# A change to a kernel

A Trainium2 kernel in raw Bass. Each change is traced through the code before it is run; then its result is given, and at the end why.

## The inputs

From the reference program:

~~~python
kernel_name = 'mk_prb_d1_jaxref_r8_d7edf2'
_drawn_inputs = setup_inputs
def setup_inputs(seed: int=0):
    np.random.seed(seed)
    _w = jnp.asarray
    def _L0_attn_setup():
        import jax, jax.numpy as jnp
        import numpy as np
        B, S, E, H = (2, 256, 256, 16)
        D = E // H
        NEG = -1e+30
        def alibi_slopes(n_heads):
            return jnp.asarray(2.0 ** (-8.0 * np.arange(1, n_heads + 1) / n_heads), dtype=jnp.float32)
        key = jax.random.key(seed)
        ks = jax.random.split(key, 5)
        sc = 0.02
        return {'x': jax.random.normal(ks[0], (B, S, E), dtype=jnp.float32), 'Wq': jax.random.normal(ks[1], (E, E), dtype=jnp.float32) * sc, 'Wk': jax.random.normal(ks[2], (E, E), dtype=jnp.float32) * sc, 'Wv': jax.random.normal(ks[3], (E, E), dtype=jnp.float32) * sc, 'Wo': jax.random.normal(ks[4], (E, E), dtype=jnp.float32) * sc, 'bo': jnp.zeros((E,), dtype=jnp.float32)}
    _L0_attn_in = _L0_attn_setup()
    def _L0_ffn_setup():
        import jax, jax.numpy as jnp
        import numpy as np
        TOP_K = 2
        key = jax.random.key(seed)
        ks = jax.random.split(key, 4)
        G, S, F, E, H = (4, 256, 256, 8, 256)
        return {'x': jax.random.normal(ks[0], (G, S, F), dtype=jnp.float32), 'router_logits': jax.random.normal(ks[1], (F, E), dtype=jnp.float32) * 0.02, 'gating_einsum': jax.random.normal(ks[2], (E, 2, H, F), dtype=jnp.float32) * 0.02, 'linear': jax.random.normal(ks[3], (E, H, F), dtype=jnp.float32) * 0.02, 'per_expert_scale': jnp.ones((E,), dtype=jnp.float32), 'router_scale': jnp.ones((F,), dtype=jnp.float32)}
    _L0_ffn_in = _L0_ffn_setup()
    _d = {'L0_attn_x': _L0_attn_in['x'], 'L0_attn_Wq': _L0_attn_in['Wq'], 'L0_attn_Wk': _L0_attn_in['Wk'], 'L0_attn_Wv': _L0_attn_in['Wv'], 'L0_attn_Wo': _L0_attn_in['Wo'], 'L0_attn_bo': _L0_attn_in['bo'], 'L0_ffn_router_logits': _L0_ffn_in['router_logits'], 'L0_ffn_gating_einsum': _L0_ffn_in['gating_einsum'], 'L0_ffn_linear': _L0_ffn_in['linear'], 'L0_ffn_per_expert_scale': _L0_ffn_in['per_expert_scale'], 'L0_ffn_router_scale': _L0_ffn_in['router_scale']}
    _x0 = _d['L0_attn_x']
    _d['L0_attn_x'] = jax.random.normal(jax.random.fold_in(jax.random.key(seed), 1), (4, 1024, 256), dtype=_x0.dtype)
    del _x0
    return _d
def setup_inputs(seed=0):
    import zlib
    import numpy as np
    out = dict(_drawn_inputs(seed))
    spreads = {'L0_attn_bo': (0.0, 0.1),
     'L0_ffn_per_expert_scale': (1.0, 0.6),
     'L0_ffn_router_scale': (1.0, 0.6)}
    factors = {'L0_attn_Wq': 8.0,
     'L0_attn_Wk': 8.0,
     'L0_attn_Wv': 3.573,
     'L0_attn_Wo': 3.581,
     'L0_ffn_router_logits': 5.078,
     'L0_ffn_gating_einsum': 4.379,
     'L0_ffn_linear': 4.382}
    for name, (base, spread) in spreads.items():
        noise = np.random.default_rng([zlib.crc32(name.encode()), seed]).standard_normal(out[name].shape)
        drawn = base * np.exp(spread * noise) if base else spread * noise
        out[name] = jnp.asarray(drawn.astype(out[name].dtype))
    for name, factor in factors.items():
        out[name] = (out[name] * factor).astype(out[name].dtype)
    return out
~~~

## The kernel

This version passes the check below. Parts that the changes do not touch are left out, as marked.

~~~python
from contextlib import ExitStack
import concourse.bass as bass
from concourse import mybir
import numpy as np
P = 128
F32 = mybir.dt.float32
BF16 = mybir.dt.bfloat16
I32 = mybir.dt.int32
U32 = mybir.dt.uint32
U16 = mybir.dt.uint16
ALU = mybir.AluOpType
ACT = mybir.ActivationFunctionType
AX_X = mybir.AxisListType.X
ds = bass.ds
B, S, D = 4, 1024, 256
NH, HD = 16, 16
TOK = B * S
NT = TOK // P
DH = D // P
NQ = NH // 4
NE, HID = 8, 256
CH = 512
NC = TOK // CH
NST = 2 * TOK // P + NE
LN_EPS, RMS_EPS = 1e-5, 1e-6
NEG = -1e30
KT = S // P
# ... lines 28 to 30 left out
R_MAX = R_ALIBI + 6
ROWS = R_MAX + 3
VW = HD + 1
# ... lines 34 to 48 left out
PRING = 3
ITEMS = [(h, qt) for h in range(4) for qt in (7, 0, 6, 1, 5, 2, 4, 3)]
NI = len(ITEMS) + 1
# ... lines 52 to 54 left out
def slot_items():
    ahead1 = [(1, k) for k in range(LEAD, NI)]
    ahead2 = [(2, k) for k in range(LEAD)]
    out, done = [], 0
    for s in range(SLOTS):
        if s < FIRST_PART:
            upto = (s + 1) * len(ahead1) // FIRST_PART
            out.append(ahead1[done:upto])
            done = upto
# ... lines 64 to 69 left out
def project(nc, ins, scratch, keep):
    with ExitStack() as ctx:
        sb = lambda name, shape, dt=F32: ctx.enter_context(nc.sbuf_tensor(name, shape, dt))
        ps = lambda name, shape: ctx.enter_context(nc.psum_tensor(name, shape, F32))
        sem = lambda name: ctx.enter_context(nc.semaphore(name))
# ... lines 75 to 77 left out
        ident, mhalf = keep["ident"], keep["mhalf"]
        x_in = sb("x_in", [P, 2, 4, D])
# ... lines 80 to 89 left out
        zeros = sb("zeros", [P, 2048])
# ... lines 91 to 119 left out
        block = ctx.enter_context(nc.Block())
        RING = 2
# ... lines 122 to 127 left out
        x_rows = ins["x"].rearrange("(c t p) d -> c p t d", c=NC, p=P)
# ... lines 129 to 131 left out
        def _(sp):
# ... lines 133 to 171 left out
        def _(pool):
# ... lines 173 to 194 left out
            def body(c, par, nxt, i):
                if nxt:
                    rstds(c + 1, 1 - par)
                for q in range(NQ):
                    pool.wait_ge(p2_ready, 4 * c + q + 1)
                    pool.tensor_tensor(parts[:, q, 2], rest[:, q % 2], parts[:, q, 1], ALU.subtract).then_inc(p3_ready, 1)
            chunks(pool, body)
        @block.vector
        def _(dve):
            dve.sem_inc(rest_ready, RING)
            dve.wait_ge(weights_in, 64)
            for dh in range(DH):
                last = dve.tensor_scalar(w_vr[:, dh, D:D + NE], w_vr[:, dh, D:D + NE], rscale[:, dh:dh + 1], None, ALU.mult)
            last.then_inc(rweight_set, 1)
            def normalise(c, par, i):
                dve.wait_ge(x_loaded[par], 16 * (i + 1))
                for t in range(4):
                    last = dve.bn_stats(stats[:, par, t], x_in[:, par, t])
# ... lines 213 to 215 left out
                for t in range(4):
                    last = dve.bn_aggr(mv[:, par, t], stats[:, par, t])
# ... lines 218 to 221 left out
                for t in range(4):
                    last = dve.tensor_scalar(xn[:, par, t], x_in[:, par, t], mv[:, par, t, 0:1],
# ... lines 224 to 230 left out
            def body(c, par, nxt, i):
                if nxt:
                    normalise(c + 1, 1 - par, i + par)
                for q in range(NQ):
                    n = 4 * c + q
                    dve.wait_ge(p1_ready, n + 1)
                    dve.wait_ge(p3_ready, n + 1)
                    dve.tensor_tensor(rest[:, q % 2], qkpsum[:, q % 2], parts[:, q, 0], ALU.subtract).then_inc(rest_ready, 1)
                    dve.wait_ge(rest_ready, n + 1 + RING)
                    dve.tensor_copy(parts[:, q, 1], rest[:, q % 2]).then_inc(p2_ready, 1)
                if nxt:
                    evacuate(c + 1, 1 - par)
            chunks(dve, body)
        @block.scalar
        def _(act):
# ... lines 246 to 251 left out
            def body(c, par, nxt, i):
# ... lines 253 to 268 left out
        def _(pe):
            pe.wait_ge(const_set, 2)
            def transposes(c, par):
                pe.wait_ge(xn_ready, c + 1)
                for dh in range(DH):
                    for t in range(4):
                        last = pe.transpose(tpsum[:, dh, t * P:(t + 1) * P], xn[:, par, t, dh * P:(dh + 1) * P], ident[:, :])
# ... lines 276 to 279 left out
            def body(c, par, nxt, i):
                pe.wait_ge(xT0_ready, c + 1)
                pe.wait_ge(xT1_ready, c + 1)
                for q in range(NQ):
                    pe.wait_ge(rest_ready, 4 * c + q + 1)
                    for dh in range(DH):
                        last = pe.matmul(qkpsum[:, q % 2], w_qk[:, dh, q], xT[:, par, dh], start=dh == 0, stop=dh == DH - 1)
                    last.then_inc(qk_ready, 1)
                if nxt:
                    transposes(c + 1, 1 - par)
                for t in range(4):
                    pe.wait_ge(v_taken, 4 * c + t + 1)
                    for dh in range(DH):
                        last = pe.matmul(vpsum[:, t % 2, 0:D + NE], xT[:, par, dh, t * P:(t + 1) * P], w_vr[:, dh],
                                         start=dh == 0, stop=dh == DH - 1)
                    last.then_inc(v_ready, 1)
            chunks(pe, body)
def route(nc, ins, scratch, keep):
    with ExitStack() as ctx:
        sb = lambda name, shape, dt=F32: ctx.enter_context(nc.sbuf_tensor(name, shape, dt))
        sem = lambda name: ctx.enter_context(nc.semaphore(name))
# ... lines 301 to 317 left out
        both = sb("both", E3, BF16)
# ... lines 319 to 321 left out
        total, total_i = sb("total", [P, NE]), sb("total_i", [P, NE], I32)
# ... lines 323 to 337 left out
        block = ctx.enter_context(nc.Block())
        per_expert = lambda a: a.rearrange("p (t a) -> p t a", a=1).to_broadcast(E3)
        @block.sync
        def _(sp):
            sp.dma_start(escale[:, :], ins["expert_scale"].partition_broadcast(P)).then_inc(scale_in, 16)
            sp.wait_ge(scale_in, 16)
        @block.gpsimd
        def _(pool):
            pool.tensor_scalar(msqe[:, :], keep["msq"][:, :], RMS_EPS, None, ALU.add).then_inc(pool_step, 1)
            pool.wait_ge(pool_step, 1)
            pool.tensor_tensor(rms[:, :], msqe[:, :], keep["mhalf"][:, 0:NT], ALU.pow).then_inc(rms_ready, 1)
            pool.iota(rank_of[:, :], pattern=[[-1, NE]], base=NE, channel_multiplier=0, allow_small_or_imprecise_dtypes=True).then_inc(pool_set, 1)
            pool.iota(tile_no[:, :, :], pattern=[[1, NST], [0, NE]], base=0, channel_multiplier=0, allow_small_or_imprecise_dtypes=True).then_inc(pool_set, 1)
# ... lines 351 to 360 left out
            pool.affine_select(out=mask[:, :], in_=mask[:, :], compare_op=ALU.is_ge, fill=NEG,
                               base=S - P, pattern=[[-1, S]], channel_multiplier=1).then_inc(pool_set, 1)
        @block.tensor
        def _(pe):
            pe.wait_ge(pool_set, 5)
            pe.wait_ge(both_ready, 1)
            rhs = both[:, :, :].rearrange("p t e -> p (t e)")
            pe.matmul(counts[:, 0, 0:NT * NE], tri[:, :], rhs, start=True, stop=True)
            pe.matmul(counts[:, 1, 0:NT * NE], ones[:, :], rhs, start=True, stop=True).then_inc(counted, 1)
        @block.scalar
        def _(act):
            act.wait_ge(shifted, 1)
            act.activation(expd[:, :, :], expd[:, :, :], ACT.Exp).then_inc(exp_ready, 1)
        @block.vector
        def _(dve):
# ... lines 376 to 399 left out
            dve.tensor_tensor(both[:, :, :], chosen[0][:, :, :], chosen[1][:, :, :], ALU.add).then_inc(both_ready, 1)
# ... lines 401 to 416 left out
                then(dve.tensor_tensor(keep["weight"][:, k], sk[:, :], pk[k][:, :], ALU.mult))
# ... lines 418 to 435 left out
                then(dve.tensor_copy(keep["slot"][:, k], slot_f[:, :]))
            then(dve.tensor_tensor(past[:, :, :], tile_no[:, :, :], ends[0:1, :].rearrange("p (a e) -> p a e", a=1).to_broadcast([1, NST, NE]), ALU.is_ge))
            then(dve.tensor_reduce(tile_f[:, :], past[:, :, :], AX_X, ALU.add))
            dve.tensor_scalar(keep["tile_expert"][:, :], tile_f[:, :], float(NE - 1), None, ALU.min).then_inc(routed, 1)
            dve.wait_ge(routed, 1)
def attend(nc, ins, scratch, keep):
    with ExitStack() as ctx:
        sb = lambda name, shape, dt=F32: ctx.enter_context(nc.sbuf_tensor(name, shape, dt))
        sem = lambda name: ctx.enter_context(nc.semaphore(name))
# ... lines 445 to 453 left out
        slots = sb("slots", [P, 2, 2, 2], I32)
        mpsum = ctx.enter_context(nc.psum_tensor("mpsum", [P, 2, S], F32))
        spsum = ctx.enter_context(nc.psum_tensor("spsum", [P, 2, CH], F32))
        cpsum = ctx.enter_context(nc.psum_tensor("cpsum", [P, 2, CH], F32))
# ... lines 458 to 474 left out
        block = ctx.enter_context(nc.Block())
        RING = 2
        def wait_apart(eng, sem, value):
            eng.wait_ge(sem, value)
            eng.sem_inc(passed, 1)
# ... lines 480 to 489 left out
        def _(sp):
            for q in range(NQ):
                sp.dma_start(qs[q][R_ALIBI:R_MAX, :, :], ins["c_q"][q]).then_inc(const_in, 16)
                sp.dma_start(ks[q][R_ALIBI:ROWS, :, :], ins["c_k"]).then_inc(const_in, 16)
            def load(b, hq):
                parts_of = scratch["qk"][hq]
                for r in range(len(Q_PART)):
                    for side, dst, part in ((0, qs[hq], Q_PART[r]), (1, ks[hq], K_PART[r])):
                        src = parts_of[part, 4 * HD * side:4 * HD * (side + 1), ds(S * b, S)]
                        sp.dma_start(dst[HD * r:HD * (r + 1), :, :], src.rearrange("(h d) t -> d h t", d=HD)).then_inc(stack_in[hq], 16)
                sp.dma_start(vs[hq][:, :, :, :].rearrange("p t h w -> p t (h w)"),
                             scratch["v"][hq][ds(S * b, S), :].rearrange("(t p) w -> p t w", p=P)).then_inc(v_in[hq], 16)
# ... lines 502 to 505 left out
            def tile_rows(t, par):
                sp.dma_start(xrows[:, par], scratch["xn"].rearrange("(i p) d -> p i d", p=P)[:, ds(2 * t, 2), :]).then_inc(rows_in[par], 16)
                sp.dma_start(slots[:, par], keep["slot"][:, :, ds(2 * t, 2)]).then_inc(rows_in[par], 16)
# ... lines 509 to 513 left out
            def body(t, b, hq, has):
                par = hq % 2
                if has(3):
                    sp.wait_ge(pv_done, PRING + NU * t)
                    load(*quad(b, hq, 3))
                if has(1):
                    maxima_rows(t + 1, (hq + 1) % NQ)
                sp.wait_ge(rows_out[par], 64 * (2 * b + hq // 2 + 1))
                if has(2):
                    tile_rows(t + 2, par)
            steps(sp, body)
            for i in range(2):
                sp.wait_ge(rows_out[i], 64 * (B * NQ // 2))
        @block.gpsimd
        def _(pool):
            def body(t, b, hq, has):
                par = hq % 2
                wait_apart(pool, rows_in[par], 32 * (2 * b + hq // 2 + 1))
                for i in range(2):
                    for k in range(2):
                        pool.indirect_dma_start(scratch["xs"], bass.IndirectOffsetOnAxis(ap=slots[:, par, k, i:i + 1].bitcast(U32), axis=0),
                                                xrows[:, par, i, :], None).then_inc(rows_out[par], 16)
                for j in range(1, NU + 1):
                    if j == NU and not has(1):
                        continue
                    mask_unit(NU * t + j, j % NU)
            def mask_unit(n, u):
                if not DIAG[u]:
                    return
                wait_apart(pool, exp_done, 4 * n + 4 + RING)
# ... lines 544 to 550 left out
        def _(dve):
            dve.sem_inc(m_taken, RING)
            dve.memset(cpsum[:, :, :], 0.0).then_inc(cleared, 1)
            def item(t, hq, k):
                n = NI * t + k
                slot = (NI * hq + k) % RING
                dve.wait_ge(m_taken, n + 1)
                wait_apart(dve, m_ready, n + 1)
                if k < NI - 1:
                    h, qt = ITEMS[k]
                    w = (qt + 1) * P
                    last = dve.tensor_tensor_reduce(junk[:, slot, 0:w], mpsum[:, slot, 0:w], keep["mask"][:, S - w:S], 1.0, 3 * NEG,
                                                    ALU.add, ALU.max, maxima[:, hq % 2, h, qt:qt + 1])
                    last.then_inc(m_taken, 1)
                    return
                mT = mpsum[0:4 * KT, slot, 0:P]
                parts = mparts[:, hq % 2]
                dve.tensor_scalar(parts[:, 0], mT, -1.0, None, ALU.mult).then_inc(max_step, 1)
                dve.wait_ge(max_step, 3 * t + 1)
                dve.scalar_tensor_tensor(mrest[:, :], mT, -1.0, parts[:, 0], ALU.mult, ALU.subtract).then_inc(m_taken, 1)
                dve.wait_ge(m_taken, n + 1 + RING)
# ... lines 572 to 575 left out
                dve.sem_inc(max_split, 1)
# ... lines 577 to 580 left out
            def body(t, b, hq, has):
                for slot in SLOT_ITEMS:
                    for j, k in slot:
                        if has(j):
                            item(t + j, (hq + j) % NQ, k)
            steps(dve, body)
        @block.scalar
        def _(act):
            act.sem_inc(exp_done, RING)
            def exps(n, u, heads):
                for h in heads:
# ... lines 592 to 597 left out
            def body(t, b, hq, has):
                for u in range(1, NU):
                    exps(NU * t + u, u, range(4))
                if has(1):
                    exps(NU * t + NU, 0, range(4))
                act.wait_ge(pv_done, NU * t + NU + PRING)
                act.activation(keep["ctxT"][:, ds(t, 1), 0:CH].rearrange("p a c -> p (a c)"), cpsum[:, 0], ACT.Copy)
                act.activation(keep["ctxT"][:, ds(t, 1), CH:S].rearrange("p a c -> p (a c)"), cpsum[:, 1], ACT.Copy).then_inc(ctx_taken, 1)
            steps(act, body)
        @block.tensor
        def _(pe):
            pe.sem_inc(pv_done, PRING)
            pe.sem_inc(ctx_taken, 1)
            pe.wait_ge(cleared, 1)
            pe.wait_ge(const_in, 16 * 2 * NQ)
            def item(t, b, hq, k):
                n = NI * t + k
                slot = (NI * hq + k) % RING
# ... lines 616 to 618 left out
                if k < NI - 1:
                    h, qt = ITEMS[k]
                    w = (qt + 1) * P
                    for c in range(0, w, CH):
                        e = min(w, c + CH)
                        last = pe.matmul(mpsum[:, slot, c:e], qs[hq][0:R_MAX, h, qt * P:(qt + 1) * P], ks[hq][0:R_MAX, h, c:e],
                                         start=True, stop=True)
                    last.then_inc(m_ready, 1)
                else:
                    pe.wait_ge(m_taken, n + RING)
                    pe.transpose(mpsum[0:4 * KT, slot, 0:P], maxima[:, hq % 2].rearrange("p h q -> p (h q)"), keep["ident"][:, :]).then_inc(m_ready, 1)
            def scores(n, hq, u, h):
                m = 4 * n + h
                pe.wait_ge(exp_done, m + 1)
                for c, kt, q0, w in UNITS[u]:
                    last = pe.matmul(spsum[:, h % 2, c:c + w], ks[hq][:, h, kt * P:(kt + 1) * P], qs[hq][:, h, q0:q0 + w],
                                     start=True, stop=True)
                last.then_inc(s_ready, 1)
            def weighted(n, t, b, hq, u):
                pe.wait_ge(exp_done, 4 * n + 4 + RING)
# ... lines 639 to 643 left out
                for c, kt, q0, w in UNITS[u]:
                    half = q0 // CH
                    for h in range(4):
                        last = pe.matmul(cpsum[32 * h:32 * h + VW, half, q0 - half * CH:q0 - half * CH + w], vs[hq][:, kt, h], probs[:, u % PRING, h, c:c + w],
                                         start=kt == 0, stop=kt == (3 if half == 0 else 7), tile_position=(0, 32 * h), skip_group_check=True)
                last.then_inc(pv_done, 1)
# ... lines 650 to 656 left out
            def body(t, b, hq, has):
                for j in range(1, NU + 1):
                    u, n = j % NU, NU * t + j
                    b1, hq1 = quad(b, hq, 1) if j == NU else (b, hq)
                    for h in range(4):
                        if j < NU or has(1):
                            if u == 0 and h == 0:
                                pe.wait_ge(mrow_in[hq1], 48 * (b1 + 1))
                            scores(n, hq1, u, h)
                        for ahead, k in SLOT_ITEMS[4 * (j - 1) + h]:
                            if has(ahead):
                                item(t + ahead, *quad(b, hq, ahead), k)
                    weighted(n - 1, t, b, hq, j - 1)
            steps(pe, body)
def experts(nc, ins, scratch, keep):
    with ExitStack() as ctx:
        sb = lambda name, shape, dt=F32: ctx.enter_context(nc.sbuf_tensor(name, shape, dt))
        sem = lambda name: ctx.enter_context(nc.semaphore(name))
        w_gu = sb("w_gu", [P, NE * DH, 2 * HID])
        w_down = sb("w_down", [P, NE * DH, D])
        rows = sb("rows", [P, 2, D])
        xT = sb("xTs", [P, 2, DH, P])
        gate = sb("gate", [P, 2, HID])
        hid = sb("hid", [P, 2, HID])
        hT = sb("hT", [P, 2, DH, P])
        y = sb("y", [P, 2, D])
        tp = ctx.enter_context(nc.psum_tensor("tp", [P, 2, CH], F32))
        gu = ctx.enter_context(nc.psum_tensor("gu", [P, 2, CH], F32))
        hp = ctx.enter_context(nc.psum_tensor("hp", [P, 2, CH], F32))
        yp = ctx.enter_context(nc.psum_tensor("yp", [P, 2, CH], F32))
        w_in = sem("w_in")
        rows_in = [sem(f"srows_in{i}") for i in range(2)]
        y_out = [sem(f"y_out{i}") for i in range(2)]
        tp_ready, xT_ready = sem("tps_ready"), sem("xTs_ready")
        gu_ready, gate_ready, hid_ready = sem("gu_ready"), sem("gate_ready"), sem("hid_ready")
        hp_ready, hT_ready = sem("hp_ready"), sem("hT_ready")
        yp_ready, y_ready = sem("yp_ready"), sem("y_ready")
        block = ctx.enter_context(nc.Block())
        xs = scratch["xs"].rearrange("(s p) d -> s p d", p=P)
        ys = scratch["ys"].rearrange("(s p) d -> s p d", p=P)
        def tiles(eng, body):
            with eng.Fori(0, NST // 2) as i:
                for par in range(2):
                    body(2 * i + par, par, i)
        @block.sync
        def _(sp):
            for e in range(NE):
                sp.dma_start(w_gu[:, e * DH:(e + 1) * DH], ins["w_gu"][:, e * DH:(e + 1) * DH]).then_inc(w_in, 16)
                sp.dma_start(w_down[:, e * DH:(e + 1) * DH], ins["w_down"][:, e * DH:(e + 1) * DH]).then_inc(w_in, 16)
                if e == 0:
                    sp.sem_inc(tp_ready, 2)
            def body(s, par, i):
                sp.wait_ge(tp_ready, s + 1)
                sp.dma_start(rows[:, par], xs[ds(s, 1)].rearrange("a p d -> (a p) d")).then_inc(rows_in[par], 16)
            tiles(sp, body)
        @block.scalar
        def _(act):
            for i in range(2):
                act.sem_inc(y_out[i], 16)
            def xT_copy(s, par):
                act.wait_ge(tp_ready, s + 1 + 2)
                act.activation(xT[:, par].rearrange("p a t -> p (a t)"), tp[:, par, 0:D], ACT.Copy).then_inc(xT_ready, 1)
            def gelu(s, par):
                act.wait_ge(gu_ready, s + 1)
                act.activation(gate[:, par], gu[:, par, 0:HID], ACT.Gelu_apprx_tanh).then_inc(gate_ready, 1)
            def store(s, par, i):
                act.wait_ge(yp_ready, s + 1)
                act.wait_ge(y_out[par], 16 * (i + 1))
                act.activation(y[:, par], yp[:, par, 0:D], ACT.Copy).then_inc(y_ready, 1)
                act.wait_ge(y_ready, s + 1)
                act.dma_start(ys[ds(s, 1)].rearrange("a p d -> (a p) d"), y[:, par]).then_inc(y_out[par], 16)
# ... lines 728 to 742 stand in the diff
        def _(dve):
            def body(s, par, i):
                dve.wait_ge(gate_ready, s + 1)
                dve.tensor_tensor(hid[:, par], gu[:, par, HID:2 * HID], gate[:, par], ALU.mult).then_inc(hid_ready, 1)
                dve.wait_ge(hp_ready, s + 1)
                dve.tensor_copy(hT[:, par].rearrange("p a t -> p (a t)"), hp[:, par, 0:HID]).then_inc(hT_ready, 1)
            tiles(dve, body)
        @block.tensor
        def _(pe):
            pe.wait_ge(w_in, 16 * 2 * NE)
            def rows_T(s, par, i):
                pe.wait_ge(rows_in[par], 16 * (i + 1))
                for dh in range(DH):
                    last = pe.transpose(tp[:, par, dh * P:(dh + 1) * P], rows[:, par, dh * P:(dh + 1) * P], keep["ident"][:, :])
                last.then_inc(tp_ready, 1)
            def gate_up(s, par):
                e = pe.value_load(keep["tile_expert"][0:1, ds(s, 1)], min_val=0, max_val=NE - 1)
                pe.wait_ge(xT_ready, s + 1)
                for dh in range(DH):
                    last = pe.matmul(gu[:, par], xT[:, par, dh], w_gu[:, ds(e * DH + dh, 1)].rearrange("p a c -> p (a c)"),
                                     start=dh == 0, stop=dh == DH - 1)
                last.then_inc(gu_ready, 1)
            def hidden_T(s, par):
                pe.wait_ge(hid_ready, s + 1)
                for dh in range(DH):
                    last = pe.transpose(hp[:, par, dh * P:(dh + 1) * P], hid[:, par, dh * P:(dh + 1) * P], keep["ident"][:, :])
                last.then_inc(hp_ready, 1)
            def down(s, par):
                e = pe.value_load(keep["tile_expert"][0:1, ds(s, 1)], min_val=0, max_val=NE - 1)
                pe.wait_ge(hT_ready, s + 1)
                for dh in range(DH):
                    last = pe.matmul(yp[:, par, 0:D], hT[:, par, dh], w_down[:, ds(e * DH + dh, 1)].rearrange("p a c -> p (a c)"),
                                     start=dh == 0, stop=dh == DH - 1)
                last.then_inc(yp_ready, 1)
# ... lines 777 to 901 stand in the diff
        keep = {
            "ident": sb("ident", [P, P]),
            "mhalf": sb("mhalf", [P, NT]),
            "mask": sb("mask", [P, S]),
            "msq": sb("msq", [P, NT]),
            "logits": sb("logits", [P, NT, NE]),
            "weight": sb("weight", [P, 2, NT]),
            "slot": sb("slot", [P, 2, NT], I32),
            "tile_expert": sb("tile_expert", [1, NST], I32),
            "ctxT": sb("ctxT", [P, B * NQ, S]),
        }
        scratch = {
            "xn": nc.dram_tensor("xn_rows", [TOK, D], F32).ap(),
            "qk": nc.dram_tensor("qk_parts", [NQ, 3, P, TOK], BF16).ap(),
            "v": nc.dram_tensor("v_rows", [NQ, TOK, 4 * VW], F32).ap(),
            "xs": nc.dram_tensor("slot_rows", [NST * P, D], F32).ap(),
            "ys": nc.dram_tensor("expert_rows", [NST * P, D], F32).ap(),
        }
        project(nc, ins, scratch, keep)
        route(nc, ins, scratch, keep)
        attend(nc, ins, scratch, keep)
        experts(nc, ins, scratch, keep)
        combine(nc, ins, scratch, keep, out)
def bf16_bits(a):
    bits = np.asarray(a, np.float32).view(np.uint32)
    return (bits >> 16).astype(np.uint16)
def constants():
    slopes = (2.0 ** (-8.0 * np.arange(1, NH + 1) / NH)).astype(np.float32)
    parts, rest = [], slopes.copy()
    for _ in range(3):
        top = (rest.view(np.uint32) & np.uint32(0xFFFF0000)).view(np.float32)
        parts.append(top)
        rest = rest - top
    c_q = np.zeros((NQ, 6, 4, S), np.float32)
    for j in range(6):
        c_q[:, j] = parts[j % 3].reshape(NQ, 4, 1)
    pos = np.arange(S)
# ... lines 939 to 973 stand in the diff
    ins = {}
    for name, a in arrays.items():
        ap = nc.dram_tensor(name, a.shape, mybir.dt.from_np(a.dtype), kind="ExternalInput").ap()
        ins[name[3:]] = ap.bitcast(BF16) if a.dtype == np.uint16 else ap
    out = nc.dram_tensor("out", (TOK, D), F32, kind="ExternalOutput").ap()
    build(nc, ins, out)
    r = run_bass_kernel_spmd(nc, [arrays], core_ids=[0])
    return r.results[0]["out"].reshape(B, S, D)
~~~

## The check

Each version is built for the chip and then run in the instruction-level simulator with its race detector on. The run must end, and the outputs must be finite and agree with the reference within bounds. A version can fail by a data race, a semaphore race, a deadlock, NaN or inf, wrong values, a read of memory that it has not written, or a refusal by the build. The simulator fills memory that was never written with NaN and refuses most reads of bytes that still belong to an earlier tile.

## Change 1, to the kernel above

~~~diff
--- before.py
+++ after.py
@@ -728,15 +728,20 @@
             xT_copy(0, 0)
             gelu(0, 0)
             xT_copy(1, 1)
-            with act.Fori(0, NST // 2 - 1) as i:
-                for odd in (1, 0):
-                    s = 2 * i + (1 if odd else 2)
-                    gelu(s, odd)
-                    xT_copy(s + 1, 1 - odd)
-                    store(s - 1, 1 - odd, i)
+            gelu(1, 1)
+            xT_copy(2, 0)
+            with act.Fori(0, NST // 2 - 2) as i:
+                for par in range(2):
+                    s = 2 * i + 2 + par
+                    gelu(s, par)
+                    xT_copy(s + 1, 1 - par)
+                    store(s - 2, par, i)
+            gelu(NST - 2, 0)
+            xT_copy(NST - 1, 1)
+            store(NST - 4, 0, NST // 2 - 2)
             gelu(NST - 1, 1)
-            store(NST - 2, 0, NST // 2 - 1)
-            store(NST - 1, 1, NST // 2 - 1)
+            for s in range(NST - 3, NST):
+                store(s, s % 2, s // 2)
             for i in range(2):
                 act.wait_ge(y_out[i], 16 + 16 * (NST // 2))
         @block.vector
@@ -777,125 +782,195 @@
             rows_T(0, 0, 0)
             gate_up(0, 0)
             rows_T(1, 1, 0)
-            with pe.Fori(0, NST // 2 - 1) as i:
-                for odd in (1, 0):
-                    s = 2 * i + (1 if odd else 2)
-                    gate_up(s, odd)
-                    hidden_T(s - 1, 1 - odd)
-                    rows_T(s + 1, 1 - odd, i + 1)
-                    down(s - 1, 1 - odd)
+            gate_up(1, 1)
+            hidden_T(0, 0)
+            rows_T(2, 0, 1)
+            with pe.Fori(0, NST // 2 - 2) as i:
+                for par in range(2):
+                    s = 2 * i + 2 + par
+                    gate_up(s, par)
+                    hidden_T(s - 1, 1 - par)
+                    rows_T(s + 1, 1 - par, i + 1 + par)
+                    down(s - 2, par)
+            gate_up(NST - 2, 0)
+            hidden_T(NST - 3, 1)
+            rows_T(NST - 1, 1, NST // 2 - 1)
+            down(NST - 4, 0)
             gate_up(NST - 1, 1)
-            for s in (NST - 2, NST - 1):
-                hidden_T(s, s % 2)
-                down(s, s % 2)
+            hidden_T(NST - 2, 0)
+            down(NST - 3, 1)
+            hidden_T(NST - 1, 1)
+            down(NST - 2, 0)
+            pe.wait_ge(y_ready, NST - 2)
+            down(NST - 1, 1)
 def combine(nc, ins, scratch, keep, out):
     with ExitStack() as ctx:
         sb = lambda name, shape, dt=F32: ctx.enter_context(nc.sbuf_tensor(name, shape, dt))
         sem = lambda name: ctx.enter_context(nc.semaphore(name))
-        w_o = sb("w_o", [P, NQ, D])
-        sel = sb("sel", [P, P])
+        NP, PB = NT // 2, KT // 2
+        LOADS = 4
+        w_o = sb("w_o", [P, DH, D])
         bias = sb("bias", [P, D])
-        inv = sb("inv", [P, 2, CH])
-        ctxn = sb("ctxn", [P, NQ, S])
-        xr = sb("xr", [P, 2, D])
+        sums = sb("sums", [P, PB, NQ, 2 * P])
+        xr = sb("xr", [P, PB, 2, D])
+        slots = sb("slots_c", [P, PB, 2, 2], I32)
+        wts = sb("wts", [P, PB, 2, 2])
+        inv = sb("inv", [P, 2, NH])
+        ctxn = sb("ctxn", [P, 2, NH, HD])
+        ctxnT = sb("ctxnT", [P, 2, 2, D])
+        yk = sb("yk", [P, 2, 2, 2, D])
         xb = sb("xb", [P, 2, D])
-        yk = sb("yk", [P, 2, 2, D])
-        slots = sb("slots_c", [P, 2, KT], I32)
-        wts = sb("wts", [P, 2, KT])
-        acc = sb("acc", [P, 2, 3, D])
-        total = ctx.enter_context(nc.psum_tensor("total_ps", [P, 2, CH], F32))
+        acc = sb("acc", [P, 3, 2, D])
+        done = sb("done", [P, 2, 2, D])
+        sumsT = ctx.enter_context(nc.psum_tensor("sumsT", [P, 2, CH], F32))
+        backT = ctx.enter_context(nc.psum_tensor("backT", [P, 2, CH], F32))
         proj = ctx.enter_context(nc.psum_tensor("proj", [P, 2, CH], F32))
         w_in = sem("wo_in")
         passed = sem("passed5")
-        x_in = [sem(f"xr_in{i}") for i in range(2)]
-        slots_in = sem("slots_in")
+        loaded = [sem(f"loaded{i}") for i in range(PB)]
         y_in = [sem(f"y_in{i}") for i in range(2)]
         out_done = [sem(f"out_done{i}") for i in range(2)]
-        total_ready, inv_ready, norm_ready = sem("total_ready"), sem("inv_ready"), sem("norm_ready")
-        proj_ready, xb_ready, acc_step, sum_ready = sem("proj_ready"), sem("xb_ready"), sem("acc_step"), sem("sum_ready")
+        sumsT_ready, inv_ready, norm_ready = sem("sumsT_ready"), sem("inv_ready"), sem("norm_ready")
+        backT_ready, ctxnT_ready, proj_ready = sem("backT_ready"), sem("ctxnT_ready"), sem("proj_ready")
+        xb_ready, acc_ready, one_ready, pair_done = sem("xb_ready"), sem("acc_ready"), sem("one_ready"), sem("pair_done")
         block = ctx.enter_context(nc.Block())
-        x_rows = ins["x"].rearrange("(g p) d -> g p d", p=P)
-        out_rows = out.rearrange("(g p) d -> g p d", p=P)
-        HALVES = NQ * 2
+        x_rows = ins["x"].rearrange("(g p) d -> p g d", p=P)
+        out_rows = out.rearrange("(g p) d -> p g d", p=P)
+        RING = 2
+        def pairs(eng, body):
+            with eng.Fori(0, B - 1) as b:
+                for p in range(1, PB + 1):
+                    body(b, p)
+            for p in range(1, PB + 1):
+                body(B - 1, p)
+        def exists(b, p):
+            return not isinstance(b, int) or PB * b + p < NP
         @block.sync
         def _(sp):
             sp.dma_start(w_o[:, :, :], ins["w_o"]).then_inc(w_in, 16)
-            sp.dma_start(sel[:, :], ins["c_sel"]).then_inc(w_in, 16)
             sp.dma_start(bias[:, :], ins["bo"].partition_broadcast(P)).then_inc(w_in, 16)
             for i in range(2):
                 sp.sem_inc(out_done[i], 16)
-            sp.sem_inc(xb_ready, 2)
-            sp.sem_inc(sum_ready, 2)
-            def finished(g, par, b, i):
-                sp.wait_ge(sum_ready, g + 1 + 2)
-                sp.dma_start(out_rows[ds(g, 1)].rearrange("a p d -> (a p) d"), acc[:, par, 2]).then_inc(out_done[par], 16)
-            with sp.Fori(0, B) as b:
-                sp.wait_ge(sum_ready, KT * b + 2)
-                sp.dma_start(slots[:, :, :], keep["slot"][:, :, ds(KT * b, KT)]).then_inc(slots_in, 16)
-                sp.dma_start(wts[:, :, :], keep["weight"][:, :, ds(KT * b, KT)]).then_inc(slots_in, 16)
-                for i in range(KT):
-                    g, par = KT * b + i, i % 2
-                    sp.wait_ge(xb_ready, g + 1)
-                    sp.dma_start(xr[:, par], x_rows[ds(g, 1)].rearrange("a p d -> (a p) d")).then_inc(x_in[par], 16)
-                    if i >= 1:
-                        finished(g - 1, 1 - par, b, i)
-                finished(KT * b + KT - 1, 1, b, KT)
+            def load(b, p):
+                g = 2 * (PB * b + p)
+                sp.dma_start(sums[:, p], keep["ctxT"][:, ds(NQ * b, NQ), 2 * P * p:2 * P * (p + 1)]).then_inc(loaded[p], 16)
+                sp.dma_start(xr[:, p], x_rows[:, ds(g, 2), :]).then_inc(loaded[p], 16)
+                sp.dma_start(slots[:, p], keep["slot"][:, :, ds(g, 2)]).then_inc(loaded[p], 16)
+                sp.dma_start(wts[:, p], keep["weight"][:, :, ds(g, 2)]).then_inc(loaded[p], 16)
+            def store(b, p):
+                sp.wait_ge(pair_done, PB * b + p + 1 + RING)
+                sp.dma_start(out_rows[:, ds(2 * (PB * b + p), 2), :], done[:, p % 2]).then_inc(out_done[p % 2], 16)
+            for p in range(PB):
+                load(0, p)
+            with sp.Fori(0, B - 1) as b:
+                for p in range(PB):
+                    store(b, p)
+                    load(b + 1, p)
+            for p in range(PB):
+                store(B - 1, p)
             for i in range(2):
-                sp.wait_ge(out_done[i], 16 + 16 * (NT // 2))
+                sp.wait_ge(out_done[i], 16 + 16 * (NP // 2))
         @block.gpsimd
         def _(pool):
-            pool.wait_ge(w_in, 48)
             with pool.Fori(0, B) as b:
-                pool.wait_ge(slots_in, 32 * (b + 1))
-                for i in range(KT):
-                    g, par = KT * b + i, i % 2
-                    pool.wait_ge(sum_ready, g + 1)
+                for p in range(PB):
+                    pool.wait_ge(loaded[p], 16 * LOADS * (b + 1))
+                    pool.wait_ge(pair_done, PB * b + p + 1)
                     pool.sem_inc(passed, 1)
-                    for k in range(2):
-                        pool.indirect_dma_start(yk[:, par, k], None, scratch["ys"],
-                                                bass.IndirectOffsetOnAxis(ap=slots[:, k, i:i + 1].bitcast(U32), axis=0)).then_inc(y_in[par], 16)
-                    pool.wait_ge(x_in[par], 16 * (KT // 2 * b + i // 2 + 1))
-                    pool.tensor_tensor(xb[:, par], xr[:, par], bias[:, :], ALU.add).then_inc(xb_ready, 1)
+                    for t in range(2):
+                        for k in range(2):
+                            pool.indirect_dma_start(yk[:, p % 2, t, k], None, scratch["ys"],
+                                                    bass.IndirectOffsetOnAxis(ap=slots[:, p, k, t:t + 1].bitcast(U32), axis=0)).then_inc(y_in[p % 2], 16)
         @block.tensor
         def _(pe):
-            pe.wait_ge(w_in, 48)
-            pe.sem_inc(inv_ready, 2)
-            with pe.Fori(0, B) as b:
-                for j in range(HALVES):
-                    n = HALVES * b + j
-                    pe.wait_ge(inv_ready, n + 1)
-                    pe.matmul(total[:, j % 2], sel[:, :], keep["ctxT"][:, ds(NQ * b + j // 2, 1), CH * (j % 2):CH * (j % 2 + 1)].rearrange("p a c -> p (a c)"),
-                              start=True, stop=True).then_inc(total_ready, 1)
-                pe.wait_ge(norm_ready, HALVES * b + HALVES)
-                for i in range(KT):
-                    g = KT * b + i
-                    pe.wait_ge(sum_ready, g + 1)
+            pe.sem_inc(norm_ready, 1)
+            pe.wait_ge(w_in, 32)
+            def turn(b, p):
+                p, b = p % PB, b + p // PB
+                pe.wait_ge(loaded[p], 16 * LOADS * (b + 1))
+                pe.wait_ge(norm_ready, PB * b + p + 1)
+                for t in range(2):
                     for q in range(NQ):
-                        last = pe.matmul(proj[:, i % 2, 0:D], ctxn[:, q, i * P:(i + 1) * P], w_o[:, q], start=q == 0, stop=q == NQ - 1)
-                    last.then_inc(proj_ready, 1)
+                        last = pe.transpose(sumsT[:, t, P * q:P * (q + 1)], sums[:, p, q, P * t:P * (t + 1)], keep["ident"][:, :])
+                last.then_inc(sumsT_ready, 1)
+            def turn_back(b, p):
+                p, b = p % PB, b + p // PB
+                pe.wait_ge(norm_ready, PB * b + p + 2)
+                for t in range(2):
+                    for dh in range(DH):
+                        last = pe.transpose(backT[:, p % 2, D * t + P * dh:D * t + P * (dh + 1)],
+                                            ctxn[:, t].rearrange("p h w -> p (h w)")[:, P * dh:P * (dh + 1)], keep["ident"][:, :])
+                last.then_inc(backT_ready, 1)
+            def project_pair(b, p):
+                p, b = p % PB, b + p // PB
+                pe.wait_ge(ctxnT_ready, PB * b + p + 1)
+                for t in range(2):
+                    for dh in range(DH):
+                        last = pe.matmul(proj[:, p % 2, D * t:D * (t + 1)], ctxnT[:, p % 2, t, P * dh:P * (dh + 1)], w_o[:, dh],
+                                         start=dh == 0, stop=dh == DH - 1)
+                last.then_inc(proj_ready, 1)
+            turn(0, 0)
+            turn_back(0, 0)
+            turn(0, 1)
+            def body(b, p):
+                if exists(b, p):
+                    turn_back(b, p)
+                    if exists(b, p + 1):
+                        turn(b, p + 1)
+                project_pair(b, p - 1)
+            pairs(pe, body)
+        @block.scalar
+        def _(act):
+            with act.Fori(0, B) as b:
+                for p in range(PB):
+                    act.wait_ge(backT_ready, PB * b + p + 1)
+                    act.wait_ge(pair_done, PB * b + p + 1)
+                    act.activation(ctxnT[:, p % 2].rearrange("p t c -> p (t c)"), backT[:, p % 2], ACT.Copy).then_inc(ctxnT_ready, 1)
         @block.vector
         def _(dve):
-            with dve.Fori(0, B) as b:
-                dve.wait_ge(slots_in, 32 * (b + 1))
-                for j in range(HALVES):
-                    n = HALVES * b + j
-                    dve.wait_ge(total_ready, n + 1)
-                    dve.reciprocal(inv[:, j % 2], total[:, j % 2]).then_inc(inv_ready, 1)
-                    dve.wait_ge(inv_ready, n + 1 + 2)
-                    dve.tensor_tensor(ctxn[:, j // 2, CH * (j % 2):CH * (j % 2 + 1)], inv[:, j % 2],
-                                      keep["ctxT"][:, ds(NQ * b + j // 2, 1), CH * (j % 2):CH * (j % 2 + 1)].rearrange("p a c -> p (a c)"),
-                                      ALU.mult).then_inc(norm_ready, 1)
-                for i in range(KT):
-                    g, par = KT * b + i, i % 2
-                    dve.wait_ge(proj_ready, g + 1)
-                    dve.wait_ge(xb_ready, g + 1 + 2)
-                    dve.tensor_tensor(acc[:, par, 0], proj[:, par, 0:D], xb[:, par], ALU.add).then_inc(acc_step, 1)
-                    dve.wait_ge(acc_step, 2 * g + 1)
-                    dve.wait_ge(y_in[par], 32 * (KT // 2 * b + i // 2 + 1))
-                    dve.scalar_tensor_tensor(acc[:, par, 1], yk[:, par, 0], wts[:, 0, i:i + 1], acc[:, par, 0], ALU.mult, ALU.add).then_inc(acc_step, 1)
-                    dve.wait_ge(acc_step, 2 * g + 2)
-                    dve.wait_ge(out_done[par], 16 * (KT // 2 * b + i // 2 + 1))
-                    dve.scalar_tensor_tensor(acc[:, par, 2], yk[:, par, 1], wts[:, 1, i:i + 1], acc[:, par, 1], ALU.mult, ALU.add).then_inc(sum_ready, 1)
+            dve.sem_inc(pair_done, RING)
+            dve.wait_ge(w_in, 32)
+            def normalise(b, p):
+                p, b = p % PB, b + p // PB
+                n = PB * b + p
+                dve.wait_ge(sumsT_ready, n + 1)
+                heads = sumsT[:, :, :].rearrange("p t (h w) -> p t h w", w=32)
+                for t in range(2):
+                    dve.reciprocal(inv[:, t], heads[:, t, :, HD]).then_inc(inv_ready, 1)
+                if not isinstance(b, int) or n > 0:
+                    dve.wait_ge(backT_ready, n)
+                dve.wait_ge(inv_ready, 2 * n + 2)
+                for t in range(2):
+                    last = dve.tensor_tensor(ctxn[:, t], heads[:, t, :, 0:HD],
+                                             inv[:, t].rearrange("p (h a) -> p h a", a=1).to_broadcast([P, NH, HD]), ALU.mult)
+                last.then_inc(norm_ready, 1)
+            def add_input(b, p):
+                p, b = p % PB, b + p // PB
+                dve.wait_ge(loaded[p], 16 * LOADS * (b + 1))
+                dve.tensor_tensor(xb[:, :, :], xr[:, p], bias[:, :].rearrange("p (a d) -> p a d", a=1).to_broadcast([P, 2, D]), ALU.add).then_inc(xb_ready, 1)
+            def total_up(b, p):
+                p, b = p % PB, b + p // PB
+                n = PB * b + p
+                dve.wait_ge(proj_ready, n + 1)
+                dve.wait_ge(xb_ready, n + 1)
+                dve.tensor_tensor(acc[:, 0].rearrange("p t d -> p (t d)"), proj[:, p % 2], xb[:, :, :].rearrange("p t d -> p (t d)"), ALU.add).then_inc(acc_ready, 1)
+                dve.wait_ge(acc_ready, n + 1)
+                dve.wait_ge(y_in[p % 2], 64 * (PB // 2 * b + p // 2 + 1))
+                for t in range(2):
+                    dve.scalar_tensor_tensor(acc[:, 1, t], yk[:, p % 2, t, 0], wts[:, p, 0, t:t + 1], acc[:, 0, t], ALU.mult, ALU.add).then_inc(one_ready, 1)
+                dve.wait_ge(out_done[p % 2], 16 * (PB // 2 * b + p // 2 + 1))
+                for t in range(2):
+                    dve.wait_ge(one_ready, 2 * n + t + 1)
+                    last = dve.scalar_tensor_tensor(done[:, p % 2, t], yk[:, p % 2, t, 1], wts[:, p, 1, t:t + 1], acc[:, 1, t], ALU.mult, ALU.add)
+                last.then_inc(pair_done, 1)
+            normalise(0, 0)
+            normalise(0, 1)
+            def body(b, p):
+                if exists(b, p + 1):
+                    normalise(b, p + 1)
+                add_input(b, p - 1)
+                total_up(b, p - 1)
+            pairs(dve, body)
 def build(nc, ins, out):
     with ExitStack() as ctx:
         sb = lambda name, shape, dt=F32: ctx.enter_context(nc.sbuf_tensor(name, shape, dt))
@@ -939,35 +1014,29 @@
     c_k = np.ones((9, 4, S), np.float32)
     c_k[0:3] = (pos // 256 * 256)[None, None, :]
     c_k[3:6] = (pos % 256)[None, None, :]
-    c_sel = np.zeros((P, P), np.float32)
-    for h in range(4):
-        c_sel[32 * h + HD, 32 * h:32 * h + 32] = 1.0
-    return bf16_bits(c_q), bf16_bits(c_k), c_sel
+    return bf16_bits(c_q), bf16_bits(c_k)
 def kernel(L0_attn_x, L0_attn_Wq, L0_attn_Wk, L0_attn_Wv, L0_attn_Wo, L0_attn_bo, L0_ffn_router_logits,
            L0_ffn_gating_einsum, L0_ffn_linear, L0_ffn_per_expert_scale, L0_ffn_router_scale):
     import concourse.bacc as bacc
     from concourse.bass_utils import run_bass_kernel_spmd
     split = lambda w: np.asarray(w).reshape(DH, P, -1).transpose(1, 0, 2)
     wq, wk = (split(w).reshape(P, DH, NQ, 4 * HD) for w in (L0_attn_Wq, L0_attn_Wk))
-    w_o = np.zeros((NQ, 4, 32, D), np.float32)
-    w_o[:, :, 0:HD] = np.asarray(L0_attn_Wo).reshape(NQ, 4, HD, D)
     w_gu = np.asarray(L0_ffn_gating_einsum).reshape(NE, 2 * HID, DH, P).transpose(3, 0, 2, 1)
     w_down = np.asarray(L0_ffn_linear).reshape(NE, DH, P, D).transpose(2, 0, 1, 3)
-    c_q, c_k, c_sel = constants()
+    c_q, c_k = constants()
     arrays = {
         "x": np.asarray(L0_attn_x).reshape(TOK, D),
         "w_qk": np.concatenate([wq, wk], axis=3),
         "w_v": split(L0_attn_Wv),
         "w_r": split(L0_ffn_router_logits),
         "router_scale": np.asarray(L0_ffn_router_scale).reshape(DH, P).T,
-        "w_o": w_o.reshape(NQ, P, D).transpose(1, 0, 2),
+        "w_o": split(L0_attn_Wo),
         "bo": np.asarray(L0_attn_bo),
         "w_gu": w_gu.reshape(P, NE * DH, 2 * HID),
         "w_down": w_down.reshape(P, NE * DH, D),
         "expert_scale": np.asarray(L0_ffn_per_expert_scale),
         "c_q": c_q,
         "c_k": c_k,
-        "c_sel": c_sel,
     }
     arrays = {"in_" + k: np.ascontiguousarray(v) for k, v in arrays.items()}
     nc = bacc.Bacc("TRN2", target_bir_lowering=False, num_devices=1)
~~~

### Trace

1. Hunks in order.
 - Experts, scalar queue: `gelu(1, 1)` and `xT_copy(2, 0)` move ahead of the loop, the loop runs `NST // 2 - 2` trips, and `store` lags by two tiles. Touches `gate`, `xT`, `y`, banks `tp`, `gu`, `yp`, and semaphores `y_ready`, `y_out`.
 - Experts, tensor queue: `down` lags by two, and the tail gains `pe.wait_ge(y_ready, NST - 2)`. Touches all four PSUM pairs.
 - `combine` is rewritten: pairs of token tiles, transposes through `sumsT` and `backT`, a scalar copy into `ctxnT`, and new semaphores.
 - Host: `c_sel` goes, and `w_o` becomes `split(L0_attn_Wo)`.

2. Experts indices. NST = 2·4096/128 + 8 = 72, so the loop has 34 trips and s runs 2..69.
 - `rows_T(s + 1, 1 - par, i + 1 + par)`: s=2 gives tile 3, index 1 = 3//2. s=3 gives tile 4, index 2. s=69 (i=33, par 1) gives tile 70, index 35. The tail has tile 71, index 35. All match `16 * (i + 1)` per parity.
 - `store(s - 2, par, i)`: tile 2i+par, index i. The tail stores 68 with 34, then 69, 70, 71 with 34, 35, 35. Each parity has 36 stores, so the final `16 + 16 * (NST // 2)` is reached.

3. Does `down(s - 2)` overwrite `yp[par]` while `store(s - 4)` reads it?
 - On the tensor queue `gate_up(s)` waits `xT_ready` s+1, which is `xT_copy(s)`. On the scalar queue that follows `store(s - 4)`, which itself waited `act.wait_ge(y_ready, s + 1)`.
 - For s=10: `xT_copy(10)` stands in turn 9, after `store(6)` of turn 8; `down(8)` is then safe.
 - Tail: `gate_up(70)` covers 66 for `down(68)`, and `gate_up(71)` covers 67 for `down(69)`. `hidden_T(71)` needs `gelu(71)`, which follows `store(68)`, so `down(70)` is safe. `down(71)` needs y of 69: the new wait for 70 covers tiles 0..69.

4. Other expert buffers.
 - `gu[par]`: `gate_up(s)` follows `hidden_T(s - 2)`, whose `hid_ready` wait covers both readers of tile s-2.
 - `gate[par]`: `gelu(s)` waits for `gate_up(s)`, by the same chain after `hid` of s-2.
 - `hp[par]`: `hidden_T(s)` is in turn s+1, after `down(s - 2)` waited `hT_ready` s-1.
 - `hT[par]`: the copy of s waits for `hidden_T(s)`, behind `down(s - 2)`. The Trainium skill states that matmuls start and complete in program order.
 - `tp[par]`: `rows_T(s + 1)` follows `gate_up(s - 1)`, which waited for that copy.
 - `xT[par]`: `xT_copy(s + 1)` waits for `rows_T(s + 1)`, behind `gate_up(s - 1)`.

5. Can experts deadlock? Turn s on the tensor queue needs xT(s), hid(s-1), rows(s+1) and hT(s-2). xT(s) comes from scalar turn s-1 before `store(s - 3)`, and hid(s-1) needs `gelu(s - 1)`. `store(s - 2)` needs `down(s - 2)` of turn s, which needs nothing from scalar turn s beyond that. The vector queue's hT(s-1) waits for `hidden_T(s - 1)`, in turn s before its end. No cycle.

6. `combine` data layout. NP = 16, PB = 4.
 - `sums[:, p]` is [128, 4, 256], as is the `ctxT` slice. `turn` puts tokens on partitions and 4·128 = 512 columns in one bank per t. Column 128q + 32h + w makes 16 heads of 32; `heads[:, t, :, HD]` is the sum row that `c_sel` formerly picked at 32h+HD.
 - Unused rows of each 32 come from the `cpsum` memset, so they are written.
 - `ctxn` holds (head, w) = 256 columns. `backT` holds t, dh, token: 512 columns. `ctxnT[:, p % 2, t, P * dh:...]` is [dims, tokens], matched by `w_o[:, dh]` from `split`. Head order 4q+h agrees with the old reshape.

7. Operand legality. `normalise` takes one PSUM input (`heads`) and `inv` in SBUF; `total_up` takes `proj` in PSUM and `xb` in SBUF. The skill allows one PSUM tensor input. Pool touches only `slots` and `yk`. Within a `proj` bank the second group's start clears only bits, after the first group has stopped, so its data survive.

8. Walk of the pair pipeline. Tensor: turn 0, back 0, turn 1; then body k: back k, turn k+1, project k-1. Vector: normalise 0 and 1; body k: normalise k+1, add k-1, total k-1.
 - `exists` at b=3: tensor p=3 gives 15 then 16, p=4 skips both; vector normalises 14 and 15 at p=1, 2. 16 of each are made.
 - p=5 in `normalise(b, p + 1)` maps to (b+1, 1), correct.

9. Could these waits form a cycle? Body k: back k needs norm k, made in vector body k-1. Turn k+1 needs `norm_ready` k+2 = 1 + norms 0..k. Vector normalise k+1 needs turn k+1 and back k, both before project. Project k-1 needs scalar copy k-1, which waits `pair_done` k = 2 + totals 0..k-3, from body k-2. Load for pair k+1 follows store k-3, also body k-2. Closed, including body 4, where `loaded[1]` must be 128 for pair 5.

10. Reuse of new buffers.
 - `sumsT`: turn n waits `norm_ready` n+1, so normalise n-1 has read it.
 - `ctxn`, one copy: `dve.wait_ge(backT_ready, n)` covers back n-1. At n=0 there is nothing to wait for.
 - `backT[p % 2]`: back n follows project n-2, which waited for copy n-2.
 - `ctxnT[p % 2]`: copy n waits `pair_done` n+1, so total n-2 is past its `proj_ready` wait.
 - `proj[p % 2]`: project n waits for copy n, hence total n-2.
 - `yk[p % 2]`: gather n waits `pair_done` n+1, so total n-2 is done.
 - `sums`, `xr`, `slots`, `wts` at p: `load(b + 1, p)` follows `pair_done` of (b, p), which depends on turn, add, gathers and weights.

11. Same-queue reuse on vector: `acc[:, 1]` has one copy. Is its read by the last op of total n-1 ordered before the write of total n? Between them stands `dve.wait_ge(acc_ready, n + 1)`, met by an instruction issued after that read; the skill calls the vector queue strict FIFO. `acc[:, 0]` is covered by both `one_ready` waits, `xb` by the preceding `acc_ready`. Read-after-write pairs each have a wait: `inv_ready` 2n+2, `xb_ready` n+1, `acc_ready` n+1, `one_ready` 2n+t+1.

12. Semaphore counts. `loaded[p]` takes 4·16 = 64 per batch, and only the full 64 releases a wait. `y_in` takes 64 per pair; n=6 (b=1, p=2) waits 64·4, pairs 0, 2, 4, 6. `out_done[p % 2]` begins at 16; pair 2 waits 32, the store of pair 0. The final wait is 16+16·8, eight stores per parity. `norm_ready` has two incrementers, but its first wait of 1 follows the tensor queue's own increment, and the first vector increment depends on it.

13. Space: the new SBUF buffers are about 54 KiB beside `ctxT` (64 KiB), far below 208 KiB. PSUM takes six banks. New names could clash only with left-out lines, which decide nothing here.

14. Weighing: no fault was found. The riskiest new access is `down(NST - 1, 1)` into `yp`, closed by `pe.wait_ge(y_ready, NST - 2)`; next is the single `acc[:, 1]`, closed by the `acc_ready` wait. The forecast is a pass, with the residue in builder details of the new access patterns.

Verdict before the run: it passes the check (chance of passing: 88 in 100).

### Result

The version passed the check.

## Why change 1 passed

A near version failed with a data race:

~~~text
PsumBankConflict: PSUM bank conflict (core 0): PE WRITE(yp) and the earlier Activation READ(yp) both use PSUM bank 7, partitions 0-31, and nothing orders them: the earlier instruction is Activation instruction #996 and engine PE is only synchronized with Activation instructions through #995.
Prior Instruction I-7528 : ACT Activation wait:S[y_out1]>=560 out=[dt.float32@y_set+256:[[512, 128], [1, 256]]] in=[dt.float32@yp_set+512:[[1024, 128], [1, 256]], 0, 1, 0] func=ActivationFunctionType.Copy  update:S[y_ready]++1
[cut]
~~~

From that version to this one:

~~~diff
--- before.py
+++ after.py
@@ -802,4 +802,5 @@
             hidden_T(NST - 1, 1)
             down(NST - 2, 0)
+            pe.wait_ge(y_ready, NST - 2)
             down(NST - 1, 1)
 def combine(nc, ins, scratch, keep, out):
~~~

The weakest place is the last write to `yp`. With `store` now two tiles behind, the scalar queue ends with `gelu(NST - 1, 1)` and then stores of tiles 69, 70 and 71 (NST is 72).

The tensor queue's last `down(NST - 1, 1)` writes `yp[:, 1]`, the slot that the store of tile 69 reads. Its only other waits lead through `hT_ready` and `hid_ready` to `gelu(71)`, which stands before that store. In the loop a later `xT_copy` orders the slot's reuse; at the end no such copy remains.

The near version lacks `pe.wait_ge(y_ready, NST - 2)`. Its message names PE writing `yp` against an Activation reading it in bank 7. The read waits `y_out1` at 560, which is 16 × 35, the store of tile 69. PE was synchronized only through #995, likely `gelu(71)`; the read is #996.

The added line waits for 70 increments, the copies of tiles 0 to 69. It cannot block: `down(69)` is issued earlier, so store 69 can finish.

The rule is in the Trainium skill's PSUM page: two engines must not touch one bank and quadrant at once. The message applies it.

On a chip. No chip run of this version is shown, and a pass in the simulator leaves that open.

The trace in hindsight. The forecast was right. Step 3 decided it: "`down(71)` needs y of 69: the new wait for 70 covers tiles 0..69" is exactly the pair that the near version's message reports. No step that bears on the verdict is false; only step 13's "about 54 KiB" is slightly high, since the new buffers come to 54,528 bytes a partition, or 53.25 KiB. Recounted: 34 loop trips, 36 stores per parity, `loaded[1]` at 128 for pair 5, `y_in` at 64·4 for pair 6, and eight output stores per parity all hold.

The pass settles, for the simulator, the doubts about `combine`: single `acc[:, 1]`, single `ctxn`, and the access patterns that step 14 left as residue. Step 13's remark on name clashes rested on left-out lines; the build accepted the names. The near run bears on `yp` alone; removing any `combine` wait was not run.

To carry over. When a software pipeline's lag grows by one tile, trace the drained tail separately: a two-slot PSUM buffer that a later tile's copy protected in the loop may need its own wait on the reader for the last write.
